# A change to a kernel

A Trainium2 kernel in raw Bass. Each change is traced through the code before it is run; then its result is given, and at the end why.

## The inputs

The reference program's inputs, by name, type and shape:

~~~text
x: float32 [12500, 128]
src: int32 [412500]
dst: int32 [412500]
edge_attr_64: float32 [412500, 64]
L0_gnn_W_in: float32 [128, 128]
L0_gnn_b_in: float32 [128]
L0_gnn_W_out: float32 [128, 128]
L0_gnn_b_out: float32 [128]
L0_gnn_w_ih: float32 [384, 256]
L0_gnn_w_hh: float32 [384, 128]
L0_gnn_b_ih: float32 [384]
L0_gnn_b_hh: float32 [384]
L1_gnn_W1: float32 [320, 128]
L1_gnn_b1: float32 [128]
L1_gnn_W2: float32 [128, 128]
L1_gnn_b2: float32 [128]
L1_gnn_Wa: float32 [64, 1]
L1_gnn_ba: float32 [1]
~~~

## The kernel

This version passes the check below. Parts that the changes do not touch are left out, as marked.

~~~python
import concourse.bass as bass
from concourse import mybir
import numpy as np
F32 = mybir.dt.float32
I32 = mybir.dt.int32
BF16 = mybir.dt.bfloat16
ALU = mybir.AluOpType
ACT = mybir.ActivationFunctionType
AXX = mybir.AxisListType.X
P = 128
N, D, E, BOND = 12500, 128, 412500, 64
NB = -(-N // P)
NPAD = NB * P
LAST = N - (NB - 1) * P
HU, HV = 13, 8
# ... lines 16 to 18 left out
assert TP * TT == E and BK >= NB
RING = 16
HALF = RING // 2
QUAD = 4
TURNS = -(-(E // P + NB) // RING)
SLOTS = TURNS * RING
assert SLOTS >= (E + NB * (P - 1)) // P
SG = 27
SCOLS = P * SG
assert SCOLS >= SLOTS + RING
# ... lines 29 to 32 left out
assert A_TURNS * RING >= (SIDE + NB * (P - 1)) // P
assert B_TURNS * RING >= (E - SIDE + 2 * NB * (P - 1)) // P
SG_S = A_TURNS * RING // P
S_COLS = 2 * P * SG_S
assert S_COLS >= S_TURNS * RING + RING
QW = 4
QUADROWS = QW * P
QPS = 5
QSTEPS = HS // HALF
QSIDE = QSTEPS // 2 * QPS
assert QSIDE >= (SIDE + NB * (QUADROWS - 1)) // QUADROWS
assert QSIDE >= (E - SIDE + NB * (P - 1) + NB * (QUADROWS - 1)) // QUADROWS
SG_Q = 5
Q_COLS = QSIDE + P * SG_Q
assert P * SG_Q >= QSIDE + QPS
MIX = 16
assert MIX >= HALF + QPS and (QSTEPS + 1) * MIX <= S_COLS
HC, CG = 110, 5
HSTEPS = TT // HC
assert HSTEPS * HC == TT and HSTEPS % 2 == 0 and HC % CG == 0 and CG * HU <= P
# ... lines 53 to 59 left out
SRC_NONE, DST_NONE = NB * P, 16000
COPIES = 5
PACKET = 11
STRIPES = 4
# ... lines 64 to 73 stand in the diff
GROUPS_D, B_GROUP, PLANES = SG * P // HALF, HS // HALF, 7
SRC_HI, SRC_LO, GATHER, LOCAL, BUCKET, SRC, DST = range(PLANES)
TRIO = 3
assert SG % TRIO == 0 and TRIO * P <= 512
GRPS = 4
DEEP = GRPS * HALF
LOOK = 2 * GRPS
assert B_GROUP % LOOK == 0 and SLOTS % (2 * DEEP) == 0
class Chain:
    def __init__(self, engine, sem):
        self.engine, self.sem, self.base, self.turn, self.per, self.n = engine, sem, 0, 0, 0, 0
    def loop(self, turn, per):
        self.turn, self.per, self.n = turn, per, 0
    def end(self, turns):
        assert self.n == self.per, (self.n, self.per)
        self.base += turns * self.per
        self.turn, self.per, self.n = 0, 0, 0
# ... lines 91 to 98 left out
    def wait(self, mark=None):
        if self.per == 0:
            self.engine.wait_ge(self.sem, self.base if mark is None else mark)
        else:
            mark = self.n if mark is None else mark
            self.engine.wait_ge(self.sem, self.turn * self.per + (self.base + mark))
# ... lines 105 to 107 left out
class Core:
    def __init__(self, nc, ins, out):
        self.nc, self.ins, self.out = nc, ins, out
# ... lines 111 to 119 left out
        self.before = sb("before", [P, P], BF16)
        self.after = sb("after", [P, P], BF16)
        self.ident_b = sb("ident_b", [P, P], BF16)
        self.ones = sb("ones", [P, P], BF16)
        self.ones_f = sb("ones_f", [P, P])
        self.zeros_b = sb("zeros_b", [P, 2], BF16)
        self.iota_b = sb("iota_b", [P, P], BF16)
# ... lines 127 to 132 stand in the diff
        self.tab = sb("tab", [P, S_COLS], I32)
        self.blk_s = sb("blk_s", [P, S_COLS], BF16)
        self.run = sb("run", [P, 2 * (NB + 1)])
        self.small = sb("small", [P, 512])
        self.flag = sb("flag", [1, 2], I32)
        self.w = sb("w", [P, 4 * D + 3 * 3 * D + 3 * D])
        self.rows = sb("rows", [1, 3 * D + 3 * D + D])
        self.b2 = sb("b2", [P, D])
        self.ba = sb("ba", [P, 1])
        self.sum_out = self.p3_flat[:, 0:(NB + 1) * (D + 1)].rearrange("p (b d) -> p b d", d=D + 1)
        self.spare = self.p3_flat[:, (NB + 1) * (D + 1):(NB + 1) * XW]
        self.bank = [nc.alloc_psum_tensor(f"bank{n}", [P, 512], F32) for n in range(8)]
        self.iota_p = self.bank[7][:, 0:P]
        def dram(name, shape, dt=F32):
            return nc.dram_tensor(name, shape, dt).ap()
# ... lines 148 to 150 left out
        self.x_pad = dram("x_padded", [NPAD, D])
# ... lines 152 to 163 left out
        self.s_xpad = nc.alloc_semaphore("x_padded_out")
        self.s_w = nc.alloc_semaphore("weights_in")
        self.s_acc0 = nc.alloc_semaphore("sums_zeroed")
    def part(self, first, words):
        return self.ring[:, first:first + words]
    def sem(self, name):
        self.stage_sems.append(self.nc.alloc_semaphore(name))
        return self.stage_sems[-1]
    def sems(self, name, n):
        return [self.sem(f"{name}{k}") for k in range(n)]
# ... lines 174 to 179 left out
def load_constants_and_count(c):
    nc, ins = c.nc, c.ins
    s_const, s_ids, s_edge = c.sem("const_in"), c.sems("ids_in", 2), c.sem("shift_in")
# ... lines 183 to 187 left out
    scratch = c.p3_flat[0:TP, :]
    raw = scratch[:, 0:2 * (TT + 1)].bitcast(I32).rearrange("p (k t) -> p k t", k=2)
    pairs = c.pairs()
    after = scratch[:, 7000:7000 + TT // 2].bitcast(BF16)
# ... lines 192 to 205 left out
    with nc.Block() as block:
        @block.sync
        def _(sp):
            ids = [ins[name].rearrange("(p t) -> p t", p=TP) for name in ("src", "dst")]
            for k in (1, 0):
                for rows in (slice(0, WHOLE), slice(WHOLE, TP)):
                    sp.dma_start(raw[rows, k, 0:TT], ids[k][rows, :]).then_inc(s_ids[k], 16)
# ... lines 213 to 219 left out
            for rows in (slice(0, WHOLE), slice(WHOLE, TP)):
                sp.dma_start(together[rows, :], pairs[rows, :, :].rearrange("p t k -> p (t k)")).then_inc(s_out, 16)
# ... lines 222 to 225 left out
        def _(act):
            act.dma_start(c.consts[:, :], ins["consts"]).then_inc(s_const, 16)
            for n, name, width, part in ((W_IN, "W_in", D, P), (W_OUT, "W_out", D, P), (W_IH1, "w_ih1", 3 * D, P),
                                         (W_IH2, "w_ih2", 3 * D, P), (W_HH, "w_hh", 3 * D, P), (W_1A, "W1a", D, P),
                                         (W_1B, "W1b", D, P), (W_2, "W2", D, P), (W_1C, "W1c", D, BOND)):
                act.dma_start(c.weight(n, width, part), ins[name]).then_inc(c.s_w, 16)
            act.dma_start(c.w[0:BOND, W_A * D:W_A * D + 1], ins["Wa"]).then_inc(c.s_w, 16)
            for n, name, width in ((B_IH, "b_ih", 3 * D), (B_HH, "b_hh", 3 * D), (B_1, "b1", D)):
                act.dma_start(c.rows[0:1, n * D:n * D + width], ins[name]).then_inc(c.s_w, 16)
            act.dma_start(c.b2[:, :], ins["b2"].to_broadcast([P, D])).then_inc(c.s_w, 16)
            act.dma_start(c.ba[:, :], ins["ba"].to_broadcast([P, 1])).then_inc(c.s_w, 16)
# ... lines 237 to 241 left out
            act.dma_start(c.x_pad[N:NPAD, :], blank_x[0:NPAD - N, :]).then_inc(s_out, 16)
            for k in (1, 0):
                act.wait_ge(s_ids[k], 32)
                nc.scalar.copy(pairs[:, :, k], raw[:, k, 0:TT]).then_inc(s_pk, 1)
# ... lines 246 to 256 left out
        def _(dve):
# ... lines 258 to 268 left out
            with dve.Fori(0, HSTEPS // 2) as i:
# ... lines 270 to 294 left out
        def _(pe):
# ... lines 296 to 299 left out
            with pe.Fori(0, HSTEPS // 2) as i:
                for n in range(2):
                    pe.wait_ge(s_dig, 4 * i + 2 * n + 2)
                    for t in range(0, HC, CG):
                        last = nc.tensor.matmul(cross, us[n][:, t:t + CG, :].rearrange("p t d -> p (t d)"),
                                                vs[n][:, t:t + CG, :].rearrange("p t d -> p (t d)"),
                                                start=False, stop=False)
                    last.then_inc(s_cnt, 1)
# ... lines 308 to 310 left out
            for t in range(CG):
                last = nc.tensor.matmul(counts, c.ident[0:CG * HU, t * HU:(t + 1) * HU],
                                        cross_s[:, t * HV:(t + 1) * HV], start=(t == 0), stop=(t == CG - 1))
            last.then_inc(s_cntd, 1)
            pe.wait_ge(s_viol, 1)
            nc.tensor.matmul(c.bank[2][0:1, 0:1], viol, c.ones_f[0:TP, 0:1], start=True, stop=True).then_inc(s_flag, 1)
def make_slot_tables(c, jobs, label, scratch):
    nc = c.nc
    part = lambda first, words: scratch[:, first:first + words]
# ... lines 320 to 326 left out
    with nc.Block() as block:
# ... lines 328 to 342 left out
        def _(dve):
            step = Chain(dve, s_step)
            step.link(nc.vector.memset(zero, 0.0))
            for k, (row, slotno, tables, col, limit, shift_by) in enumerate(jobs):
# ... lines 347 to 349 left out
                starts, blocks = part(576, sg).bitcast(I32), part(640, sg).bitcast(I32)
# ... lines 351 to 366 left out
                nc.vector.tensor_scalar(blocks, past, float(NB), None, ALU.min).then_inc(s_made, 1)
                nc.vector.tensor_scalar(nodes, past, float(NB), float(P), ALU.min, ALU.mult).then_inc(s_made, 1)
                step.link(nc.vector.tensor_tensor_scan(tiles, cnt, zero, 0.0, ALU.add, ALU.add))
                nc.vector.tensor_tensor(rest, tiles, cnt, ALU.subtract).then_inc(s_made, 1)
# ... lines 371 to 377 left out
S_STARTS, S_BLOCKS, D_STARTS, D_BLOCKS = 0, 32, 64, 96
def sort_by_dst(c):
# ... lines 380 to 382 left out
    s_sc, s_bsc = c.sems("sort_scattered", PT), c.sems("sort_bonds_scattered", PT)
# ... lines 384 to 394 left out
    run = c.run[0:TP, 0:NB]
    TU = TT // PT
    with nc.Block() as block:
# ... lines 398 to 425 left out
        def _(pe):
            unsorted = nc.tensor.value_load(c.flag[0:1, 0:1], min_val=0, max_val=E)
            with pe.If(unsorted > 0):
                with pe.Fori(0, TU) as i:
# ... lines 430 to 435 left out
        def _(pool):
            unsorted = nc.gpsimd.value_load(c.flag[0:1, 0:1], min_val=0, max_val=E)
            with pool.If(unsorted > 0):
                with pool.Fori(0, TU) as i:
# ... lines 440 to 461 left out
def list_ids_by_slot(c):
    nc = c.nc
    s_tab, s_raw, s_cast, s_turned = c.sem("l_tables"), c.sems("l_raw_in", 2), c.sem("l_cast"), c.sem("l_turned")
    s_dst, s_step, s_made, s_out = c.sem("l_dst_copied"), c.sem("l_steps"), c.sem("l_made"), c.sems("l_out", 2)
    STEPS, W = SG // TRIO, TRIO * P
    area = lambda first, words: c.p3_flat[:, first:first + words]
    starts = area(0, SG).bitcast(I32)
    blocks = area(64, SCOLS // 2).bitcast(BF16)
    raw = [area(2048 + n * 2 * W, 2 * W).bitcast(I32) for n in range(2)]
    ids = [area(4096 + n * 2 * W, 2 * W).rearrange("p (s k e) -> p s k e", s=TRIO, k=2) for n in range(2)]
    late, whole = area(5888, W).rearrange("p (g k) -> p g k", k=HALF), area(6400, W).bitcast(I32).rearrange("p (g k) -> p g k", k=HALF)
# ... lines 473 to 476 left out
    with nc.Block() as block:
        @block.sync
        def _(sp):
            with nc.allow_non_contiguous_dma(reason="one start per partition"):
                sp.dma_start(starts, c.d_tables[0].rearrange("o (s p) -> p (o s)", p=P)).then_inc(s_tab, 16)
            sp.dma_start(blocks, c.d_tables[2].to_broadcast([P, SCOLS])).then_inc(s_tab, 16)
# ... lines 483 to 500 left out
        def _(dve):
# ... lines 502 to 509 left out
            for t in range(STEPS):
# ... lines 511 to 518 left out
                step.link(nc.vector.tensor_tensor(plane(LOCAL), plane(DST), grouped(blocks[:, t * W:(t + 1) * W]), ALU.subtract))
# ... lines 520 to 522 left out
                nc.vector.tensor_scalar(plane(GATHER).bitcast(I32), plane(SRC), float(N - 1), None, ALU.min).then_inc(s_made, 1)
# ... lines 524 to 529 left out
        def _(pe):
            for t in range(STEPS):
# ... lines 532 to 534 left out
                for j in range(TRIO):
                    for k in range(2):
                        last = nc.tensor.transpose(turned[k][t % 2][:, j * P:(j + 1) * P], ids[t % 2][:, j, k, :], c.ident)
                last.then_inc(s_turned, 1)
        @block.scalar
        def _(act):
            for t in range(STEPS):
# ... lines 542 to 544 left out
                nc.scalar.copy(lists[t % 2][:, :, DST, :], grouped(turned[1][t % 2])).then_inc(s_dst, 1)
def sum_in_first(c):
    nc = c.nc
    s_tab, s_ready, s_zero, s_go = c.sem("p_tables"), c.sem("p_iota"), c.sem("p_zeroed"), c.sem("p_go")
    s_ids, s_g = c.sems("p_ids_in", LOOK), c.sems("p_gathered", DEEP)
# ... lines 550 to 556 stand in the diff
    top = DEEP * W
    hot = [c.part(top + n * HALF * P, HALF * P).rearrange("p (k b) -> p k b", k=HALF) for n in range(2)]
    top += 2 * HALF * P
    ids = [c.part(top + n * 6 * HALF, 6 * HALF).rearrange("p (f k) -> p f k", k=HALF) for n in range(LOOK)]
    top += LOOK * 6 * HALF
    his = [c.part(top + n * HALF * HU, HALF * HU).bitcast(BF16).rearrange("p (s k d) -> p s k d", s=2, k=HALF) for n in range(2)]
    top += 2 * HALF * HU
    los = [c.part(top + n * HALF * HV, HALF * HV).bitcast(BF16).rearrange("p (s k d) -> p s k d", s=2, k=HALF) for n in range(2)]
    top += 2 * HALF * HV
    cross_s = [c.part(top + s * HALF * HV, HALF * HV)[0:HALF * HU, :] for s in range(2)]
# ... lines 567 to 575 stand in the diff
        @block.sync
        def _(sp):
            def load_ids(u, g):
                sp.dma_start(ids[g][:, 0:4, :].rearrange("p f k -> p (f k)"), c.slots_d[:, bass.ds(u, 1), 0:4 * HALF]
# ... lines 580 to 586 left out
            with sp.Fori(0, TURNS_P) as i:
# ... lines 588 to 590 left out
            for g in range(LOOK):
                sp.wait_ge(s_ids[g], 32 * TURNS_P + 32)
# ... lines 593 to 595 left out
                sp.dma_start(c.cnt_dram[1 + s:2 + s, :].rearrange("o (u v) -> (o u) v", u=HU),
                             totals[:, s * HV:(s + 1) * HV]).then_inc(s_out, 16)
            sp.wait_ge(s_out, 32)
        @block.vector
# ... lines 600 to 606 stand in the diff
                u = i * LOOK + (LOOK * ahead + g)
                dve.wait_ge(s_ids[g], 32 * i + (32 * ahead + 32))
                local = ids[g][:, LOCAL, :]
                nc.vector.tensor_tensor(hot[g % 2], local.unsqueeze(2).to_broadcast([P, HALF, P]),
                                        c.iota_p.unsqueeze(1).to_broadcast([P, HALF, P]), ALU.is_equal).then_inc(s_hot, 1)
                dve.wait_ge(s_digits_read, u + 1)
                for hot_d, plane, width in ((his[g % 2], SRC_HI, HU), (los[g % 2], SRC_LO, HV)):
                    for s in range(2):
                        digit = ids[g][:, plane + 4 * s, :].bitcast(I32)
# ... lines 616 to 634 stand in the diff
                        if k % 2 == 0:
                            dve.wait_ge(s_agg, u * PAIRS + (GRPS * PAIRS + r + 1))
                        to = c.acc[:, bass.ds(blocks[k], 1), :].rearrange("p o d -> p (o d)")
                        dve.wait_ge(s_acc, u * HALF + (k + 2 * BANKS))
# ... lines 639 to 649 stand in the diff
                nc.vector.tensor_copy(cross_s[s], cross[s]).then_inc(s_cross, 1)
            dve.wait_ge(s_counted, 2)
            nc.vector.tensor_copy(totals, counts).then_inc(s_cnt, 1)
# ... lines 653 to 658 stand in the diff
                rows_k = E // COPIES
                into = c.bond_d[bass.ds(aside + k * rows_k, rows_k), :]
# ... lines 661 to 685 stand in the diff
            with pool.Fori(0, TURNS_P) as i:
                for g in range(LOOK):
                    u = i * LOOK + g
                    pool.wait_ge(s_ids[g], 32 * i + 32)
                    pool.wait_ge(s_agg, u * PAIRS + PAIRS)
                    pool.sem_inc(s_go, 1)
                    for k in range(HALF):
                        at = g % GRPS * HALF + k
                        pool.indirect_dma_start(
                            out=gath[:, at, 0:D], out_offset=None, in_=c.ins["x"],
# ... lines 696 to 698 left out
        def _(pe):
# ... lines 700 to 702 left out
            pe.wait_ge(s_zero, 2)
            def count(u, g):
                pe.wait_ge(s_digits, u * 4 + 4)
                for s in range(2):
                    last = nc.tensor.matmul(cross[s], his[g % 2][:, s, :, :].rearrange("p k d -> p (k d)"),
                                            los[g % 2][:, s, :, :].rearrange("p k d -> p (k d)"),
                                            start=False, stop=False, skip_group_check=True)
                last.then_inc(s_digits_read, 1)
            def blank(start):
                for s in range(2):
                    last = nc.tensor.matmul(cross[s], c.zeros_b[:, 0:1].to_broadcast([P, HALF * HU]),
                                            c.zeros_b[:, 0:1].to_broadcast([P, HALF * HV]),
                                            start=start, stop=not start, skip_group_check=True)
                return last
            blank(True)
            with pe.Fori(0, TURNS_P) as i:
                for g in range(LOOK):
# ... lines 720 to 722 left out
                    for r in range(PAIRS):
                        pe.wait_ge(s_acc, u * HALF + (2 * r + 2))
                        for k in range(2 * r, 2 * r + 2):
                            at = g % GRPS * HALF + k
                            pe.wait_ge(s_g[at], 32 * i + 16 * (g // GRPS + 1))
                            last = nc.tensor.matmul(c.bank[r % BANKS][:, k % 2 * W:(k % 2 + 1) * W], hot[g % 2][:, k, :],
                                                    gath[:, at, :], start=True, stop=True)
                        last.then_inc(s_agg, 1)
            blank(False).then_inc(s_counted, 1)
            pe.wait_ge(s_cross, 2)
            for s in range(2):
                for t in range(HALF):
                    last = nc.tensor.matmul(counts[:, s * HV:(s + 1) * HV], c.ident[0:HALF * HU, t * HU:(t + 1) * HU],
                                            cross_s[s][:, t * HV:(t + 1) * HV], start=(t == 0), stop=(t == HALF - 1),
                                            skip_group_check=True)
            last.then_inc(s_counted, 1)
def sort_records(c):
    nc = c.nc
    s_tab, s_run, s_first, s_go = c.sem("r_tables"), c.sem("r_run_in"), c.sem("r_first"), c.sem("r_go")
    s_ids, s_bond, s_sc = c.sems("r_ids_in", GRPS), c.sems("r_bonds_in", DEEP), c.sems("r_scattered", DEEP)
    s_hot, s_t, s_tc = c.sem("r_hot"), c.sem("r_turned"), c.sem("r_turned_copied")
    s_rank, s_read, s_x, s_xv, s_pos = (c.sem("r_ranks"), c.sem("r_ranks_read"), c.sem("r_x_done"),
# ... lines 745 to 747 left out
    top = DEEP * REC
    ids = [c.part(top + n * 4 * HALF, 4 * HALF).rearrange("p (f k) -> p f k", k=HALF) for n in range(GRPS)]
    top += GRPS * 4 * HALF
    hist = [c.part(top + n * (HALF * BK1 // 2), HALF * BK1 // 2).bitcast(BF16).rearrange("p (k b) -> p k b", k=HALF)
            for n in range(2)]
    top += HALF * BK1
# ... lines 754 to 762 stand in the diff
    pos = c.small[:, 128:128 + DEEP].bitcast(I32)
    run = c.run[0:1, :].rearrange("p (s b) -> p s b", s=2)
    ranks = c.bank[0][:, 0:QUAD * BK1].rearrange("p (k b) -> p k b", k=QUAD)
    turned = [c.bank[1 + n][:, 0:QUAD * P // 2].bitcast(BF16).rearrange("p (k b) -> p k b", k=QUAD) for n in range(2)]
    found = [c.bank[3 + n][:, :].rearrange("p (k d) -> p k d", k=QUAD) for n in range(2)]
    with nc.Block() as block:
        @block.sync
        def _(sp):
# ... lines 771 to 779 left out
            sp.dma_start(c.blk_s[:, 0:Q_COLS], c.q_tables[2].to_broadcast([P, Q_COLS])).then_inc(s_tab, 16)
            def load_bonds(u, g, turn):
                starts = slot_values(c, mybir.EngineType.SP, D_STARTS, u * HALF, HALF)
                for k, start in zip(range(g * HALF, (g + 1) * HALF), starts):
                    sp.wait_ge(s_sc[k], turn)
# ... lines 785 to 791 left out
            for part in range(SPARTS):
                if part:
                    sp.wait_ge(c.s_copy[part + 1], 16)
                with sp.Fori(part * (TURNS_R // SPARTS), (part + 1) * (TURNS_R // SPARTS)) as i:
# ... lines 796 to 808 left out
        def _(dve):
# ... lines 810 to 832 left out
            with dve.Fori(0, TURNS_R) as i:
# ... lines 834 to 838 left out
        def _(pe):
            pe.sem_inc(s_xv, 4)
            pe.wait_ge(s_run, 32)
            def count(weights, j, q):
                hot_src = hist[q // 2 % 2][:, QUAD * q % HALF + j, :]
                return nc.tensor.matmul(ranks[:, j, :], weights[:, :], hot_src, start=False, stop=False,
                                        skip_group_check=True)
            def add_total(first, last, j, q):
                hot_src = hist[q // 2 % 2][:, QUAD * q % HALF + j, :]
                return nc.tensor.matmul(ranks[:, first:last, :], c.ones[:, :],
                                        hot_src.unsqueeze(1).to_broadcast([P, last - first, BK1]),
                                        start=False, stop=False, skip_group_check=True)
            def turn_hot(i, q):
                pe.wait_ge(s_hot, i * QUADS + (2 * (q // 2) + 1))
                pe.wait_ge(s_tc, i * QUADS + (q + 1))
                for j in range(QUAD):
                    last = nc.tensor.transpose(turned[q % 2][:, j, :], hot[q // 2 % 2][:, QUAD * q % HALF + j, :], c.ident_b[:, :])
                last.then_inc(s_t, 1)
            def rank(i, q):
                pe.wait_ge(s_hot, i * QUADS + (2 * (q // 2) + 2))
                for j in range(QUAD):
                    last = count(c.before, j, q)
                    if j < QUAD - 1:
                        add_total(j + 1, QUAD, j, q)
                last.then_inc(s_rank, 1)
# ... lines 864 to 867 left out
                    if j:
                        add_total(0, j, j, q)
            def find(i, q):
                blocks = slot_values(c, mybir.EngineType.PE, D_BLOCKS, i * DEEP + QUAD * q, QUAD)
# ... lines 872 to 881 stand in the diff
            for s in range(2):
                nc.tensor.matmul(ranks, c.ones_f[0:1, :], run[:, s, :].unsqueeze(1).to_broadcast([1, QUAD, BK1]),
                                 start=True, stop=False, skip_group_check=True)
                with pe.Fori(s * (TURNS_R // 2), (s + 1) * (TURNS_R // 2)) as i:
# ... lines 886 to 891 left out
        def _(act):
            def copy_hot(i, q):
                act.wait_ge(s_t, i * QUADS + (q + 1))
                nc.scalar.copy(hot_t[q % 2], turned[q % 2]).then_inc(s_tc, 1)
            copy_hot(0, 0)
            with act.Fori(0, TURNS_R) as i:
                for q in range(QUADS):
# ... lines 899 to 903 left out
                    nc.scalar.copy(rec[:, ks, IDS:IDS + 2], ids[q // 2][:, 2:4, QUAD * q % HALF:QUAD * q % HALF + QUAD]
                                   .rearrange("p j k -> p k j")).then_inc(s_xv, 1)
                    act.wait_ge(s_x, i * QUADS + (q + 1))
                    nc.scalar.copy(rec[:, ks, XS:XS + D], found[q % 2]).then_inc(s_xv, 1)
        @block.gpsimd
        def _(pool):
            pool.wait_ge(s_first, 1)
            for s in range(2):
                with pool.Fori(s * (TURNS_R // 2), (s + 1) * (TURNS_R // 2)) as i:
# ... lines 913 to 922 left out
def sum_rest(c):
    nc = c.nc
    s_zero, s_step, s_go = c.sem("s_zeroed"), c.sem("s_steps"), c.sem("s_go")
    s_ids, s_win, s_g = c.sems("s_ids_in", LOOK), c.sems("s_windows_in", 4), c.sems("s_gathered", DEEP)
# ... lines 927 to 929 left out
    PAIRS, IN_BANKS, W = HALF // 2, 2, D + 1
    GROUPS = ((0, 3), (3, QPS))
    gath = c.part(0, DEEP * W).rearrange("p (k r) -> p k r", k=DEEP)
    top = DEEP * W
# ... lines 934 to 938 left out
    assert top + LOOK * 2 * HALF <= RINGW
# ... lines 940 to 943 left out
    with nc.Block() as block:
        @block.sync
        def _(sp):
# ... lines 947 to 960 left out
            for n, edges in enumerate(c.edges):
                with sp.Fori(n * (QSTEPS // 2 // LOOK), (n + 1) * (QSTEPS // 2 // LOOK)) as i:
# ... lines 963 to 971 left out
        def _(dve):
            step = Chain(dve, s_step)
            nc.vector.memset(gath[:, :, D:W], 1.0).then_inc(s_zero, 1)
            nc.vector.memset(c.sum_out, 0.0).then_inc(s_zero, 1)
            dve.wait_ge(s_zero, 2)
# ... lines 977 to 981 left out
            def prepare_out(i, g, h, ahead=0):
# ... lines 983 to 985 left out
                step.link(nc.vector.tensor_tensor(
                    lo.rearrange("p (j k) -> p j k", k=QW), win[:, g % 2 * QPS + a:g % 2 * QPS + b, :, 0],
                    c.blk_s[:, bass.ds(i * (LOOK * QPS) + ((g + LOOK * ahead) * QPS + a), b - a)]
                    .unsqueeze(2).to_broadcast([P, b - a, QW]), ALU.subtract))
# ... lines 990 to 992 left out
            def add_in(u, r, blocks):
                dve.wait_ge(s_agg_in, u * PAIRS + (GRPS * PAIRS + r + 1))
                for k in range(2 * r, 2 * r + 2):
                    to = c.acc[:, bass.ds(blocks[k], 1), :].rearrange("p o d -> p (o d)")
# ... lines 997 to 999 left out
            def add_out(u, j, blocks):
                dve.wait_ge(s_agg_out, u * QPS + (2 * QPS + j + 1))
                to = c.sum_out[:, bass.ds(blocks[HALF + j], 1), :].rearrange("p o d -> p (o d)")
# ... lines 1003 to 1007 left out
            with dve.Fori(0, QSTEPS // LOOK) as i:
                step.loop(i, LOOK * 2)
                for g in range(LOOK):
                    u, g1, ahead = i * LOOK + g, (g + 1) % LOOK, (g + 1) // LOOK
                    prepare_in(i, g1, ahead)
                    blocks = slot_values(c, mybir.EngineType.DVE, S_BLOCKS, u * MIX, HALF + QPS)
                    add_out(u, 0, blocks)
                    add_in(u, 0, blocks)
                    add_out(u, 1, blocks)
                    add_out(u, 2, blocks)
# ... lines 1018 to 1028 left out
        def _(pool):
            pool.wait_ge(s_zero, 2)
# ... lines 1031 to 1042 left out
        def _(pe):
# ... lines 1044 to 1047 left out
            pe.wait_ge(s_zero, 2)
            def sum_out(u, g, j):
# ... lines 1050 to 1053 left out
                for k in range(QW):
                    last = nc.tensor.matmul(out_bank[j], hot_out[:, j * QW + k, :], win[:, g % 2 * QPS + j, k, 2:2 + W],
                                            start=(k == 0), stop=(k == QW - 1))
                last.then_inc(s_agg_out, 1)
            def sum_in(i, g, r):
# ... lines 1059 to 1062 left out
                for k in range(2 * r, 2 * r + 2):
                    pe.wait_ge(s_g[g % GRPS * HALF + k], 16 * (LOOK // GRPS) * i + 16 * (g // GRPS + 1))
                    last = nc.tensor.matmul(in_bank[r % IN_BANKS][:, k % 2 * W:(k % 2 + 1) * W], hot_in[:, g % 2 * HALF + k, :],
                                            gath[:, g % GRPS * HALF + k, :], start=True, stop=True)
                last.then_inc(s_agg_in, 1)
# ... lines 1068 to 1079 left out
def node_update(c):
    nc, ins = c.nc, c.ins
    s_go, s_tab = c.sem("go3"), c.sem("n_tables")
    s_in, s_step, s_t, s_tc = c.sems("n_in", XSLOTS), c.sem("n_steps"), c.sem("n_transposed"), c.sem("n_copied")
    s_zero, s_col, s_fold, s_folded = c.sem("n_zeroed"), c.sem("n_bias_in"), c.sem("n_folds"), c.sem("n_folds_copied")
    s_bias, s_biases, s_rc, s_mean = c.sem("n_bias_pieces"), c.sems("n_bias_rows", 3), c.sem("n_counts"), c.sem("n_means")
    s_gate, s_sig, s_pre, s_tanh = c.sem("n_gates"), c.sem("n_sig"), c.sem("n_pre"), c.sem("n_tanh")
    s_y, s_var, s_std, s_h, s_ht, s_htc = c.sem("n_y"), c.sem("n_var"), c.sem("n_std"), c.sem("n_h"), c.sem("n_ht"), c.sem("n_htc")
    s_pq, s_high, s_q, s_rem, s_mid, s_low = (c.sem("n_pq"), c.sem("n_p_high"), c.sem("n_q_copied"), c.sem("n_p_rest"),
                                              c.sem("n_p_mid"), c.sem("n_p_low"))
    s_hout, s_qout = c.sems("n_h_out", 2), c.sems("n_q_out", 2)
    W = D + 1
    top = [0]
    def place(words, part=P, dt=F32):
# ... lines 1094 to 1120 left out
    with nc.Block() as block:
        @block.sync
        def _(sp):
            sp.wait_ge(s_zero, 4)
            with nc.allow_non_contiguous_dma(reason="one value per partition"):
                sp.dma_start(col_in[:, 0:1], ins["b_in"]).then_inc(s_col, 16)
                sp.dma_start(col_out[:, 1:2], ins["b_out"]).then_inc(s_col, 16)
            for n in range(XSLOTS):
                sp.dma_start(xs[n], c.x_pad[n * P:(n + 1) * P, :]).then_inc(s_in[n], 16)
            sp.dma_start(c.tab[S_STARTS:S_STARTS + 1, :], c.s_tables[0]).then_inc(s_tab, 16)
            sp.dma_start(c.tab[S_BLOCKS:S_BLOCKS + 1, :], c.s_tables[1]).then_inc(s_tab, 16)
            sp.dma_start(c.blk_s[:, :], c.s_tables[2].to_broadcast([P, S_COLS])).then_inc(s_tab, 16)
# ... lines 1133 to 1137 left out
            def reload(i, j):
                b = i * TURN + j
                sp.wait_ge(s_y, b + 1)
                sp.dma_start(xs[j % XSLOTS], c.x_pad[bass.ds((b + XSLOTS) * P, P), :]).then_inc(s_in[j % XSLOTS], 16)
# ... lines 1142 to 1148 left out
        def _(dve):
            step = Chain(dve, s_step)
            nc.vector.memset(col_in, 0.0).then_inc(s_zero, 1)
            nc.vector.memset(col_out, 0.0).then_inc(s_zero, 1)
            nc.vector.memset(third, 0.0).then_inc(s_zero, 1)
            dve.wait_ge(s_zero, 3)
            nc.vector.memset(third[:, 2:3], 1.0).then_inc(s_zero, 1)
            nc.vector.memset(has, 1.0).then_inc(s_zero, 1)
            step.mark(nc.vector.tensor_scalar(rc_in, c.acc[:, :, D], 1.0, None, ALU.max))
            step.mark(nc.vector.tensor_scalar(rc_out, c.sum_out[:, :, D], 1.0, None, ALU.max))
            dve.wait_ge(s_zero, 5)
# ... lines 1160 to 1179 left out
            nc.vector.tensor_tensor(piece[0], rest, piece[1], ALU.subtract).then_inc(s_bias, 1)
            nc.vector.tensor_tensor(b1_piece[0], b1_rest, b1_piece[1], ALU.subtract).then_inc(s_bias, 1)
            def gru(i, j):
# ... lines 1183 to 1190 left out
                nc.vector.tensor_tensor(y, keep, drop, ALU.subtract).then_inc(s_y, 1)
# ... lines 1192 to 1210 left out
            def normalise(b, n, turn):
                if not isinstance(turn, int):
                    dve.wait_ge(s_hout[n], 16 * turn)
                    dve.wait_ge(s_ht, b - 1)
                nc.vector.tensor_scalar(h1[n], flat(nodes[:, bass.ds(b, 1), :]), mv[:, bass.ds(b, 1), 0],
                                        rstd[:, bass.ds(b, 1)], ALU.subtract, ALU.mult).then_inc(s_h, 1)
            def split(b, n):
                parts = flat(c.p3_b[:, bass.ds(b, 1), :])
                dve.wait_ge(s_high, b + 1)
                nc.vector.tensor_tensor(rem[n], c.bank[2 + n][:, 0:D], parts[:, 0:D], ALU.subtract).then_inc(s_rem, 1)
            def lowest(b, n):
                parts = flat(c.p3_b[:, bass.ds(b, 1), :])
                dve.wait_ge(s_mid, b + 1)
                nc.vector.tensor_tensor(parts[:, 2 * D:3 * D], rem[n], parts[:, D:2 * D], ALU.subtract).then_inc(s_low, 1)
# ... lines 1225 to 1234 left out
            dve.wait_ge(s_low, NB)
        @block.tensor
        def _(pe):
            pe.wait_ge(c.s_w, 15 * 16)
            pe.wait_ge(s_zero, 4)
# ... lines 1240 to 1242 left out
            nc.tensor.matmul(c.bank[2][:, 0:3 * D], col_in, c.weight(W_IH1, 3 * D), start=True, stop=False,
                             skip_group_check=True)
            nc.tensor.matmul(c.bank[2][:, 0:3 * D], col_out, c.weight(W_IH2, 3 * D), start=False, stop=False,
                             skip_group_check=True)
            nc.tensor.matmul(c.bank[2][:, 0:2 * D], third, row(B_HH, 2 * D), start=False, stop=False,
                             skip_group_check=True)
            nc.tensor.matmul(c.bank[2][:, 0:3 * D], third, row(B_IH, 3 * D), start=False, stop=True,
                             skip_group_check=True)
# ... lines 1251 to 1269 left out
            def gate(i, j):
# ... lines 1271 to 1274 left out
                nc.tensor.matmul(gates[n][:, 0:3 * D], in_t, c.weight(W_IH1, 3 * D), start=True, stop=False,
                                 skip_group_check=True)
                nc.tensor.matmul(gates[n][:, 0:3 * D], out_t, c.weight(W_IH2, 3 * D), start=False, stop=False,
                                 skip_group_check=True)
                nc.tensor.matmul(gates[n][:, 0:2 * D], x_t, c.weight(W_HH, 2 * D), start=False, stop=False,
                                 skip_group_check=True)
                nc.tensor.matmul(gates[n][:, 0:3 * D], has_t[n], rows9[:, 0:3 * D], start=False, stop=True,
                                 skip_group_check=True)
# ... lines 1283 to 1298 left out
            def products(b, n):
                pe.wait_ge(s_htc, b + 3)
                if not isinstance(b, int) or b > 1:
                    pe.wait_ge(s_rem, b - 1)
# ... lines 1303 to 1318 left out
        def _(act):
# ... lines 1320 to 1324 left out
            def copy(b, n):
                act.wait_ge(s_t, b + 3)
                act.wait_ge(s_gate, b + 1)
                nc.scalar.copy(m_t[n], turned[n][:, 0:3 * P]).then_inc(s_tc, 1)
                nc.scalar.copy(has_t[n], turned[n][0:9, 3 * P:4 * P]).then_inc(s_tc, 1)
# ... lines 1330 to 1352 left out
            def copy_h(b, n):
# ... lines 1354 to 1356 left out
                nc.scalar.copy(hT[n], turned[n][:, 0:P]).then_inc(s_htc, 1)
            def pieces(i, n):
                b = 2 * i + n
                parts = flat(c.p3_b[:, bass.ds(b, 1), :])
                act.wait_ge(s_pq, b + 1)
                nc.scalar.copy(parts[:, 0:D], c.bank[2 + n][:, 0:D]).then_inc(s_high, 1)
                if not isinstance(i, int) or i:
                    act.wait_ge(s_qout[n], 16 * i)
                nc.scalar.copy(q[n], c.bank[4 + n][:, 0:D]).then_inc(s_q, 1)
                act.wait_ge(s_rem, b + 1)
                nc.scalar.copy(parts[:, D:2 * D], rem[n]).then_inc(s_mid, 1)
# ... lines 1368 to 1392 left out
def messages(c):
    nc = c.nc
    s_zero, s_step, s_go = c.sem("m_zeroed"), c.sem("m_steps"), c.sem("m_go")
    s_ld, s_g = c.sems("m_loaded", RING), c.sems("m_gathered", RING)
    s_idx, s_hot, s_t, s_tc, s_x = c.sem("m_index"), c.sem("m_onehot"), c.sem("m_transposed"), c.sem("m_t_copied"), c.sem("m_pre_done")
    s_pre, s_w, s_msg, s_agg, s_acc = c.sem("m_pre_added"), c.sem("m_weights"), c.sem("m_msg"), c.sem("m_sum_done"), c.sem("m_added")
    EW = BOND + 2
    top = RING * EW
# ... lines 1401 to 1407 left out
    hot_t = [c.part(top + n * (QUAD * P // 2), QUAD * P // 2).bitcast(BF16) for n in range(2)]
# ... lines 1409 to 1415 left out
    with nc.Block() as block:
# ... lines 1417 to 1426 left out
        def find(dve, step, i, g):
# ... lines 1428 to 1430 left out
            nc.vector.tensor_scalar(gidx[g], edge[:, a:b, IDS + 1], float(N - 1), None, ALU.min).then_inc(s_idx, 1)
# ... lines 1432 to 1438 left out
        def _(dve):
            step = Chain(dve, s_step)
            nc.vector.memset(c.acc[:, :, :], 0.0).then_inc(s_zero, 1)
            nc.vector.memset(gath[:, :, D:D + 1], 0.0).then_inc(s_zero, 1)
            nc.vector.memset(c.p3[:, NB, :], 0.0).then_inc(s_zero, 1)
            dve.wait_ge(s_zero, 3)
# ... lines 1445 to 1448 left out
            def add_gathered(i, q):
                dve.wait_ge(s_x, i * QUADS + (q + 1))
                for k in range(QUAD * q, QUAD * (q + 1)):
                    dve.wait_ge(s_g[k], 16 * i + 16)
                for h in range(2):
                    rows = gath[:, QUAD * q + 2 * h:QUAD * q + 2 * h + 2, :]
                    x = x_bank[h][:, 0:2 * (D + 1)].rearrange("p (k d) -> p k d", k=2)
                    nc.vector.tensor_tensor(rows[:, :, 0:D], x[:, :, 0:D], rows[:, :, 0:D], ALU.add).then_inc(s_pre, 1)
                    nc.vector.tensor_copy(rows[:, :, D], x[:, :, D]).then_inc(s_pre, 1)
            add_gathered(0, 0)
            with dve.Fori(0, S_TURNS) as i:
# ... lines 1460 to 1469 left out
                blocks = slot_values(c, mybir.EngineType.DVE, S_BLOCKS, i * RING, HALF)
# ... lines 1471 to 1479 left out
                blocks = slot_values(c, mybir.EngineType.DVE, S_BLOCKS, i * RING + HALF, HALF)
# ... lines 1481 to 1487 left out
        def _(pool):
            pool.wait_ge(s_zero, 3)
# ... lines 1490 to 1505 left out
        def _(pe):
# ... lines 1507 to 1510 left out
            pe.wait_ge(s_zero, 3)
            def transposes(i, q, first=False):
# ... lines 1513 to 1519 left out
                for j in range(QUAD):
                    last = nc.tensor.transpose(b_bank[q % 2][0:BOND, j * P:(j + 1) * P],
                                               edge[:, QUAD * q + j, 0:BOND], c.ident)
                last.then_inc(s_t, 1)
            def products(i, q):
                blocks = slot_values(c, mybir.EngineType.PE, S_BLOCKS, i * RING + QUAD * q, QUAD)
                pe.wait_ge(s_tc, i * (2 * QUADS) + 2 * (q + 1))
                for j in range(QUAD):
# ... lines 1528 to 1531 left out
                    nc.tensor.matmul(out, bond, c.weight(W_1C, D + 1, BOND), start=True, stop=False,
                                     skip_group_check=True)
                    p = c.p3_b[:, bass.ds(blocks[j], 1), :].rearrange("p o d -> p (o d)")
                    nc.tensor.matmul(out[:, 0:D], hot, p[:, 0:D], start=False, stop=False, skip_group_check=True)
                    nc.tensor.matmul(out[:, 0:D], hot, p[:, D:2 * D], start=False, stop=False,
                                     skip_group_check=True)
                    last = nc.tensor.matmul(out[:, 0:D], hot,
p[:, 2 * D:3 * D],
                                            start=False, stop=True, skip_group_check=True)
                last.then_inc(s_x, 1)
# ... lines 1542 to 1545 left out
            with pe.Fori(0, S_TURNS) as i:
                def sum_up(q):
                    for r in range(2 * q, 2 * q + 2):
                        pe.wait_ge(s_acc, i * RING + (2 * r + 2))
                        pe.wait_ge(s_msg, i * RING + (2 * r + 2 + RING))
                        for j in range(2):
                            k = 2 * r + j
                            last = nc.tensor.matmul(sums[r % 2][:, j * (D + 1):(j + 1) * (D + 1)], onehot[:, k, :],
                                                    msg[:, k, :], start=True, stop=True)
                        last.then_inc(s_agg, 1)
# ... lines 1556 to 1560 left out
        def _(act):
            def copies(i, q, first=False):
                act.wait_ge(s_t, i * QUADS + (q + 1 + QUADS))
                if not first:
                    act.wait_ge(s_x, i * QUADS + (q - 1))
                nc.scalar.copy(hot_t[q % 2], t_bank[q % 2][:, :]).then_inc(s_tc, 1)
                nc.scalar.copy(bond_t[q % 2], b_bank[q % 2][0:BOND, :]).then_inc(s_tc, 1)
# ... lines 1568 to 1584 left out
def finish(c):
    nc = c.nc
    s_go = c.sem("go5")
    s_step, s_in, s_t, s_tc, s_y2, s_y, s_var, s_std = (c.sem("f_steps"), c.sems("f_in", 2), c.sem("f_t"), c.sem("f_tc"),
# ... lines 1589 to 1601 left out
    with nc.Block() as block:
        @block.sync
        def _(sp):
# ... lines 1605 to 1612 left out
            sp.dma_start(c.out[(NB - 1) * P:N, :], nodes[0:LAST, NB - 1, :]).then_inc(s_out, 16)
# ... lines 1614 to 1683 left out
def kernel(x, src, dst, edge_attr_64, L0_gnn_W_in, L0_gnn_b_in, L0_gnn_W_out, L0_gnn_b_out, L0_gnn_w_ih,
# ... lines 1685 to 1703 left out
    given, ins = {}, {}
    for name, array in arrays.items():
        given[f"in_{name}"] = np.ascontiguousarray(array)
        ins[name] = nc.dram_tensor(f"in_{name}", array.shape, mybir.dt.from_np(array.dtype), kind="ExternalInput").ap()
# ... lines 1708 to 1710 left out
~~~

## The check

Each version is built for the chip and then run in the instruction-level simulator with its race detector on. The run must end, and the outputs must be finite and agree with the reference within bounds. A version can fail by a data race, a semaphore race, a deadlock, NaN or inf, wrong values, a read of memory that it has not written, or a refusal by the build. The simulator fills memory that was never written with NaN and refuses most reads of bytes that still belong to an earlier tile.

## Change 1, to the kernel above

~~~diff
--- before.py
+++ after.py
@@ -64,10 +64,6 @@
 assert E % (COPIES * STRIPES * PACKET) == 0
 SPARTS = 4
 assert TURNS % SPARTS == 0
-XPARTS = 14
-XB = NB // XPARTS
-assert XB * XPARTS == NB and XPARTS % 2 == 0
-XFROM = 19
 XSLOTS = 7
 WHOLE = TP // 16 * 16
 RINGW = 10528
@@ -127,6 +123,7 @@
         self.p3 = sb("p3", [P, NB + 1, XW])
         self.p3_flat = self.p3[:, :, :].rearrange("p a b -> p (a b)")
         self.p3_b = self.p3_flat.bitcast(BF16).rearrange("p (b d) -> p b d", d=PIECES)
+        self.p3_x = self.p3_flat[:, 0:(NB + 1) * D].rearrange("p (b d) -> p b d", d=D)
         self.acc = sb("acc", [P, NB + 1, D + 1])
         self.acc_flat = self.acc[:, :, :].rearrange("p a b -> p (a b)")
         self.ring = sb("ring", [P, RINGW])
@@ -550,7 +547,7 @@
     s_hot, s_digits, s_agg, s_acc = c.sem("p_hot"), c.sem("p_digit_hot"), c.sem("p_summed"), c.sem("p_added")
     s_digits_read, s_counted, s_cross = c.sem("p_digits_read"), c.sem("p_counted"), c.sem("p_cross_copied")
     s_cnt, s_out = c.sem("p_counts"), c.sem("p_counts_out")
-    s_x, s_high, s_rem, s_mid, s_low = c.sems("p_x_in", 2), c.sem("p_x_high"), c.sem("p_x_rest"), c.sem("p_x_mid"), c.sem("p_x_low")
+    s_x = c.sem("p_x_in")
     PAIRS, BANKS, W = HALF // 2, 4, D + 1
     TURNS_P = B_GROUP // LOOK
     gath = c.part(0, DEEP * W).rearrange("p (k r) -> p k r", k=DEEP)
@@ -567,9 +564,6 @@
     top += 2 * HALF * HV
     totals = c.part(top, 2 * HV)[0:HU, :]
     assert top + 2 * HV <= RINGW
-    x = [c.blk_s[:, 2 * n * XB * D:2 * (n + 1) * XB * D].bitcast(F32).rearrange("p (b d) -> p b d", d=D) for n in range(2)]
-    rows = c.x_pad.rearrange("(b p) d -> p b d", p=P)
-    pieces = lambda n, k: c.p3_b[:, bass.ds(n * XB, XB), k * D:(k + 1) * D]
     cross = [c.bank[4 + s][0:HALF * HU, 0:HALF * HV] for s in range(2)]
     counts = c.bank[6][0:HU, 0:2 * HV]
     with nc.Block() as block:
@@ -600,7 +594,7 @@
         def _(dve):
             nc.vector.tensor_copy(c.iota_p, c.iota).then_inc(s_ready, 1)
             nc.vector.memset(gath[:, :, D:W], 1.0).then_inc(s_zero, 1)
-            nc.vector.memset(c.p3_b[:, NB, :], 0.0).then_inc(s_zero, 1)
+            nc.vector.memset(c.p3_x[:, NB - 1:NB + 1, :], 0.0).then_inc(s_zero, 1)
             dve.wait_ge(s_zero, 2)
             dve.wait_ge(s_ready, 1)
             def mark(i, g, ahead=0):
@@ -616,19 +610,10 @@
                         nc.vector.tensor_tensor(hot_d[:, s, :, :], digit.unsqueeze(2).to_broadcast([P, HALF, width]),
                                                 c.iota_p[:, 0:width].unsqueeze(1).to_broadcast([P, HALF, width]),
                                                 ALU.is_equal).then_inc(s_digits, 1)
-            def rest_of_x(n, part):
-                dve.wait_ge(s_high, n + 1)
-                nc.vector.tensor_tensor(x[part], x[part], pieces(n, 0), ALU.subtract).then_inc(s_rem, 1)
-            def low_of_x(n, part):
-                dve.wait_ge(s_mid, n + 1)
-                nc.vector.tensor_tensor(pieces(n, 2), x[part], pieces(n, 1), ALU.subtract).then_inc(s_low, 1)
-            def turn(i, split=None):
+            def turn(i):
                 for g in range(LOOK):
                     u = i * LOOK + g
                     mark(i, (g + 1) % LOOK, ahead=(g + 1) // LOOK)
-                    if split is not None and g % 2 == 0:
-                        part = g // 4
-                        low_of_x(split * 2 + part, part) if g % 4 else rest_of_x(split * 2 + part, part)
                     blocks = slot_values(c, mybir.EngineType.DVE, D_BLOCKS, u * HALF, HALF)
                     for k in range(HALF):
                         r, cols = k // 2, slice(k % 2 * W, (k % 2 + 1) * W)
@@ -639,11 +624,8 @@
                         nc.vector.tensor_tensor(to, c.bank[r % BANKS][:, cols], to, ALU.add).then_inc(s_acc, 1)
             mark(0, 0)
             dve.wait_ge(s_tab, 32)
-            with dve.Fori(0, XFROM) as i:
+            with dve.Fori(0, TURNS_P) as i:
                 turn(i)
-            with dve.Fori(0, XPARTS // 2) as i:
-                turn(i + XFROM, split=i)
-            dve.wait_ge(s_low, XPARTS)
             dve.wait_ge(s_acc, HS + 2 * BANKS)
             dve.wait_ge(s_counted, 1)
             for s in range(2):
@@ -653,6 +635,9 @@
             dve.wait_ge(s_cnt, 1)
         @block.scalar
         def _(act):
+            act.wait_ge(s_zero, 2)
+            act.dma_start(c.p3_x[:, 0:NB - 1, :], c.ins["x"][0:(NB - 1) * P, :].rearrange("(b p) d -> p b d", p=P)).then_inc(s_x, 16)
+            act.dma_start(c.p3_x[0:LAST, NB - 1, :], c.ins["x"][(NB - 1) * P:N, :]).then_inc(s_x, 16)
             act.dma_start(c.x_pad[0:N, :], c.ins["x"]).then_inc(c.s_xpad, 16)
             aside = nc.scalar.value_load(c.flag[0:1, 1:2], min_val=0, max_val=E + P)
             for k in range(COPIES):
@@ -661,25 +646,7 @@
                 act.dma_start(into.rearrange("(s a r) b -> a s (r b)", s=STRIPES, r=PACKET),
                               c.ins["bond"][k * rows_k:(k + 1) * rows_k, :].rearrange(
                                   "(s a r) b -> a s (r b)", s=STRIPES, r=PACKET)).then_inc(c.s_copy[k], 16)
-            act.wait_ge(c.s_xpad, 16)
-            act.wait_ge(s_zero, 2)
-            def load(n, part):
-                act.dma_start(x[part], rows[:, bass.ds(n * XB, XB), :]).then_inc(s_x[part], 16)
-            def split(i, part):
-                n = 2 * i + part
-                act.wait_ge(s_x[part], 16 * i + 16)
-                nc.scalar.copy(pieces(n, 0), x[part]).then_inc(s_high, 1)
-                act.wait_ge(s_rem, n + 1)
-                nc.scalar.copy(pieces(n, 1), x[part]).then_inc(s_mid, 1)
-            for part in range(2):
-                load(part, part)
-            with act.Fori(0, XPARTS // 2 - 1) as i:
-                for part in range(2):
-                    split(i, part)
-                    act.wait_ge(s_low, 2 * i + (part + 1))
-                    load(2 * i + (part + 2), part)
-            for part in range(2):
-                split(XPARTS // 2 - 1, part)
+            act.wait_ge(s_x, 32)
         @block.gpsimd
         def _(pool):
             pool.wait_ge(s_zero, 2)
@@ -754,9 +721,8 @@
     hot = [c.part(top + n * (HALF * P // 2), HALF * P // 2).bitcast(BF16).rearrange("p (k b) -> p k b", k=HALF)
            for n in range(2)]
     top += HALF * P
-    hot_t = [c.part(top + n * (QUAD * P // 2), QUAD * P // 2).bitcast(BF16).rearrange("p (k b) -> p k b", k=QUAD)
-             for n in range(2)]
-    top += QUAD * P
+    hot_t = [c.part(top + n * QUAD * P, QUAD * P).rearrange("p (k b) -> p k b", k=QUAD) for n in range(2)]
+    top += 2 * QUAD * P
     junk = c.part(top, QUAD * BK1).rearrange("p (k b) -> p k b", k=QUAD)
     assert top + QUAD * BK1 <= RINGW
     posf = c.small[:, 64:64 + DEEP].rearrange("p (q j) -> p q j", j=QUAD)
@@ -872,10 +838,9 @@
                 pe.wait_ge(s_tc, i * QUADS + (q + 3))
                 pe.wait_ge(s_xv, i * (2 * QUADS) + 2 * (q + 1))
                 for j in range(QUAD):
-                    x = c.p3_b[:, bass.ds(blocks[j], 1), :].rearrange("p o d -> p (o d)")
-                    for n in (2, 1, 0):
-                        last = nc.tensor.matmul(found[q % 2][:, j, :], hot_t[q % 2][:, j, :], x[:, n * D:(n + 1) * D],
-                                                start=(n == 2), stop=(n == 0), skip_group_check=True)
+                    x = c.p3_x[:, bass.ds(blocks[j], 1), :].rearrange("p o d -> p (o d)")
+                    last = nc.tensor.matmul(found[q % 2][:, j, :], hot_t[q % 2][:, j, :], x, start=True, stop=True,
+                                            skip_group_check=True)
                 last.then_inc(s_x, 1)
             pe.sem_inc(s_tc, 2)
             turn_hot(0, 0)
~~~

### Trace

1. Hunks in order.
- Constants XPARTS, XB and XFROM go; XSLOTS stays.
- New view `p3_x`: the first (NB+1)*D words of `p3_flat` as fp32 blocks of 128.
- sum_in_first semaphores: `s_x` becomes one semaphore; `s_high`, `s_rem`, `s_mid`, `s_low` go.
- Views `x` (in `blk_s`), `rows` and `pieces` go.
- The DVE memset covers `p3_x` blocks NB-1 and NB instead of `p3_b` block NB.
- `rest_of_x` and `low_of_x` go; one loop of TURNS_P replaces two; the `s_low` wait goes.
- ACT gets a wait on `s_zero`, two DMAs into `p3_x`, and a final wait `s_x` 32. It loses the split loops and the waits on `c.s_xpad`, `s_high`'s partners and `s_low`.
- sort_records: `hot_t` becomes fp32, twice the words.
- `find`: three bf16 matmuls become one fp32 matmul into `found` (banks 3 and 4).

2. Sizes. NB = 98, (NB-1)*P = 12416, LAST = 84. `p3_x` covers 99*128 = 12672 words. Does it fit in `p3_flat`? `sum_out` takes 99*129 = 12771 words of the same tensor and passes, so it fits.

3. Coverage of `p3_x`. The first DMA writes blocks 0..96 on 128 partitions from x rows 0..12415; source `(b p) d -> p b d` gives [128, 97, 128], equal to the destination. Block 0 partition 5 holds row 5; block 50 partition 5 holds row 6405; block 96 partition 127 holds row 12415. The second writes partitions 0..83 of block 97 from rows 12416..12499. Partitions 84..127 of block 97 and all of block 98 come from the memset. Every word that `find` can select, up to block NB, is written before use, so one-hot zeros never meet NaN.

4. Is the overlap of the memset with the second DMA ordered? `s_zero` receives one from the `gath` memset and one from the `p3_x` memset, nothing else printed. `act.wait_ge(s_zero, 2)` therefore needs both complete, and it precedes both DMAs. The pool wait and PE wait on 2 keep their meaning.

5. DMA legality. The destination takes partitions from dim 0, the later dims stay in a row, the last run is 512 bytes. Runs: 128*97 = 12416, over 16 engines 776 each, far below the 65,535 that the Trainium skill's DMA page gives as the HWDGE limit. For 84 partitions the spray is k = 14 at most, 6 rows each. No cast: fp32 to fp32.

6. `s_x`: two DMAs share it, each +16. Partial values would be ambiguous, but the only wait is 32, the sum of all increments. ACT reaches it after issuing the copies; nothing the DMAs need depends on ACT afterwards, so no cycle.

7. Who else holds those bytes at this time? The early write is new: formerly only the first blocks and block NB were touched early. list_ids_by_slot keeps `raw`, `ids`, `late`, `whole` and perhaps `lists` in `p3_flat`. Could its output DMA still be reading? `load_ids` here reads `c.slots_d` directly in its printed part, with no list-stage semaphore printed, so that output must have landed before this stage; its final wait is in left-out lines 483 to 500. Within this stage `gath`, `hot`, `his`, `los` are in `ring`, accumulators in `acc`; none overlaps `p3`. The bond copies are DRAM to DRAM.

8. DVE loop. Formerly 19 + 7 = 26 turns, matching the TURNS_P loops of SP, PE and pool in the passing version. Now `dve.Fori(0, TURNS_P)` calls `turn(i)`, u = 0..7 first, 104..111 at i = 13, 200..207 last. The last trip marks u = 208 ahead, as i + XFROM = 25 did; `s_ids` reaches 32*TURNS_P + 32. `s_acc` ends at the same HS + 2*BANKS. Removed DVE operations incremented only `s_rem` and `s_low`, both gone with their waits.

9. Removed waits on ACT: `c.s_xpad` 16, `s_x`, `s_rem`, `s_low`. The last three guarded `blk_s` and pieces that no longer exist. The first matters: node_update SP loads `xs[n]` from `c.x_pad` after `sp.wait_ge(s_zero, 4)` and the two bias loads, with no `s_xpad` wait printed there. Does another wait remain? The semaphore is allocated in Core beside `s_w` and `s_acc0`, not through `c.sem`, as one that outlives a stage, and `c.s_w` is indeed waited stages later. A wait in sort_records, sum_rest or `kernel` would be in left-out lines; this stays undecided on the printed code.

10. Visibility to sort_records. PE reads `p3_x` there without `s_x`. ACT ends its block only after 32, the full count of both DMAs, and the `Block` end joins the engines as it did for the pieces written by DVE and ACT. The DVE zeros are ordered too, through `s_zero` waits on DVE itself.

11. Space in sort_records. REC is left out; records carry bond 64, two ids, x 128 and likely a one: about 195. The `run` view gives BK1 = 99. Then 32*195 = 6240, ids 128, hist 792, hot 1024, hot_t 2*512 = 1024, junk 396: 9604 words of 10528, 924 words (3696 bytes) spare. A refusal would need REC of 224 or more.

12. `hot_t` writer: `nc.scalar.copy(hot_t[q % 2], turned[q % 2])` reads bf16 PSUM and writes fp32 SBUF, [P, 4, 128] both; ones and zeros convert exactly. The views are plain fp32 ring words, no stale bitcast. Buffer parity and `s_tc`/`s_x` counts are unchanged: one increment per copy, one per `find`.

13. `find`: stationary fp32 [128, 128], moving fp32 [128, 128], output 128 columns, within one bank. Mixed dtypes? No, both became fp32. For j = 0..3, `start=True` clears the bank's written bits but not data; each group is one closed matmul, so clearing after j = 0 loses nothing. `last` is j = 3, and matmuls complete in program order, so `s_x` covers all four. For q = 0, 5 and 7 the banks alternate 3, 4, 4 as before.

14. Values. One-hot times fp32 x selects the row, as sum_in_first already multiplies fp32 `hot` by fp32 `gath`. The three-piece sum gave the same number. Later `p3` users (`sum_out`, `p3_b` in node_update, `memset(c.p3[:, NB, :])`) rewrite their own data; none of the printed ones reads the old pieces.

15. Weighing: no certain fault. The riskiest new access is the early DMA into `p3_x`, closed by `act.wait_ge(s_zero, 2)` and `act.wait_ge(s_x, 32)`. The remaining doubt is `c.s_xpad`: without another wait, the node_update load would be a DRAM race. Its cross-stage allocation makes a surviving wait more likely. Forecast: the version should pass.

Verdict before the run: it passes the check (chance of passing: 78 in 100).

### Result

The version failed with a data race.

~~~text
RaceCondition: Single-core race (core 0)
READ(x_padded) without proper synchronization with prior op WRITE(x_padded) that updates x_padded_out to 16, but this READ only waited on x_padded_out >= 0. Both are SDMA packets (numbered per (queue, engine) ring, over the whole run, in the order their producers registered them): prior is packets on HWDGE queue of Activation (qActDynamicHW) engines 0,1,2,3,4,5,6,7,8,9,10,11,12,13,14,15 (#22 on engine 0); current is packets on HWDGE queue of SP (qSPDynamicHW) engines 0,1,2,3,4,5,6,7,8,9,10,11,12,13,14,15 (#5533 on engine 0): different DMA queues, and nothing but a waited semaphore orders packe [cut]
Prior Instruction I-2604 : ACT DMACopy out=[dt.float32@x_padded_set:[[12500, 128], [1, 12500]]] in=[dt.float32@in_x_set:[[12500, 128], [1, 12500]]] queue=qActDynamicHW mode=Copy oob_is_err=True cce_op=AluOpType.bypass single_packet=False ant_dge_precooked=False  update:S[x_padded_out]+=16
Current Instruction I-11338 :  SP DMACopy out=[dt.float32@ring_set+512:[[10528, 128], [1, 128]], R64[SP_bcreg0_lo:SP_bcreg0_hi]] in=[dt.float32@x_padded_set:R[SP_tmp_11336][[128, 128], [1, 128]], R64[SP_bcreg0_lo:SP_bcreg0_hi]] queue=qSPDynamicHW mode=Copy oob_is_err=True cce_op=AluOpType.bypass single_packet=False ant_dge_precooked=True  update:S[n_in4]+=16
~~~

## Trying a fix

Step 9 found it: `x_padded_out` is `c.s_xpad`, raised to 16 by ACT's I-2604, and SP's I-11338 in node_update (`n_in4`, the register-addressed `reload`) waited only for 0. The message is cut afterwards. Restoring ACT's wait before its block ends covers every later reader.

~~~diff
--- before.py
+++ after.py
@@ -648,4 +648,5 @@
                                   "(s a r) b -> a s (r b)", s=STRIPES, r=PACKET)).then_inc(c.s_copy[k], 16)
             act.wait_ge(s_x, 32)
+            act.wait_ge(c.s_xpad, 16)
         @block.gpsimd
         def _(pool):
~~~

ACT again waits for the full 16 of `c.s_xpad` before the `Block` joins the engines, the ordering on which the passing version's loads from `c.x_pad` rested. The increment comes from ACT's own earlier DMA, so no cycle arises. No space or count changes, and the direct `p3_x` loads stay. What remains is a fault hidden behind the race, such as wrong values from the fp32 `find`, which looks unlikely. Chance of passing: 91 in 100.

The patched version passed the check.

The run confirms that ACT's wait for `c.s_xpad` closes the race and that no second fault stood behind it; the patched version was not run on a chip. It cures the fault, and the direct `p3_x` loads stay. It gives up the overlap of the `x_pad` copy with the stages between. `sp.wait_ge(c.s_xpad, 16)` in node_update, before the `xs[n]` loads, would keep that overlap for the printed reads, but no run tested it.

## Why change 1 failed

The rule is in the message and in the Trainium skill's DMA page: a DMA's data is ordered by its completion semaphore. Before the change ACT waited for the full count inside sum_in_first, and the block end passed that order on.

No chip run is shown, and harm there is unclear. The `s_copy` DMAs follow on the same queue, printed SP lines wait for three of them, and the page calls their increments strongly ordered after earlier writes of each engine. By the page's divisor rule, a slowest dim of 1875 gives 15 engines, leaving engine 15 uncovered unless software splits it otherwise. The message, as far as it is printed, names no such order.

The trace in hindsight. Step 9 reached the exact place and did not follow it: it called the matter undecided, and step 15 decided it by "Its cross-stage allocation makes a surviving wait more likely". Allocation outside a stage shows that a semaphore may be waited on later, not that it is. The printed code leaned the other way. `s_w` and `s_copy` have printed waits in later stages, while the only printed wait on `c.s_xpad` was the deleted one. The start of the node_update SP block is printed without a gap from `sp.wait_ge(s_zero, 4)` to the `xs[n]` loads, and `reload` waits only on `s_y`.

Step 10 rightly let the block end carry `s_x`, but did not apply the same test to the `x_pad` copy: with its wait gone, the block end carries nothing for it. The recounts of steps 3, 5 and 8 hold, and the patched version built and passed with the sizes of step 11.

To carry over. When a change deletes a wait on a DMA's semaphore, check whether that wait also ordered later accesses to the same buffer, in later stages too, and count the waits left on the semaphore; if none is printed, and nothing else printed orders the later access, treat it as unordered.
